# A change to a kernel

A Trainium2 kernel in Tile for eight cores. Each change is traced through the code before it is run; then its result is given, and at the end why.

## The inputs

From the reference program:

~~~python
kernel_name = 'mk_conv_attn_hybrid_d2_conv_nchw256_r2_8e67aa'
~~~

The reference program's inputs, by name, type and shape, before any split over the cores:

~~~text
x: bfloat16 [2, 128, 32, 32]
L0_conv_gn_weight: bfloat16 [128]
L0_conv_gn_bias: bfloat16 [128]
L0_conv_qkv_weight: bfloat16 [384, 128]
L0_conv_out_weight: bfloat16 [128, 128]
L0_conv_out_bias: bfloat16 [128]
L1_attn_Wk: bfloat16 [128, 128]
L1_attn_bk: bfloat16 [128]
L1_attn_Wq: bfloat16 [128, 128]
L1_attn_bq: bfloat16 [128]
L1_attn_Wv: bfloat16 [128, 128]
L1_attn_bv: bfloat16 [128]
L1_attn_Wr: bfloat16 [128, 128]
L1_attn_br: bfloat16 [128]
L1_ffn_Wr: bfloat16 [128, 8]
L1_ffn_br: bfloat16 [8]
L1_ffn_ln_g: bfloat16 [8, 128]
L1_ffn_ln_b: bfloat16 [8, 128]
L1_ffn_W1: bfloat16 [8, 128, 512]
L1_ffn_b1: bfloat16 [8, 512]
L1_ffn_W2: bfloat16 [8, 512, 128]
L1_ffn_b2: bfloat16 [8, 128]
~~~

## The kernel

This version passes the check below.

~~~python
import math
import ml_dtypes
import numpy as np
import concourse.bass as bass
from concourse import mybir
AF = mybir.ActivationFunctionType
ALU = mybir.AluOpType
AX = mybir.AxisListType
BF = mybir.dt.bfloat16
F32 = mybir.dt.float32
I32 = mybir.dt.int32
RG = [list(range(8))]
EPS = 1e-5
SAFE = 1e30
HALF_BITS = int(np.float32(0.5).view(np.int32))
def input_shard_spec():
    return {}
def kernel(tc, ins, outs):
    nc = tc.nc
    out = outs[0]
    PE, ACT, DVE, POOL, SP = (mybir.EngineType.PE, mybir.EngineType.Activation, mybir.EngineType.DVE,
                              mybir.EngineType.Pool, mybir.EngineType.SP)
    eye = np.eye(128, dtype=np.float32)
    hmask = np.kron(np.eye(8), np.ones((16, 16))).astype(np.float32)
    one0 = np.zeros((128, 128), np.float32)
    one0[0, :] = 1.0
    cb = np.concatenate([eye, np.ones((128, 128), np.float32), one0, hmask], axis=1)
    cbf_d = nc.inline_tensor(cb.astype(ml_dtypes.bfloat16), name="cbf")
    gmask = np.kron(np.eye(16), np.full((8, 8), 1.0 / 8)).astype(np.float32)
    hm4 = np.kron(np.eye(4), np.ones((32, 1))).astype(np.float32)
    cfm = np.concatenate([gmask, hm4, hm4 / math.sqrt(128.0), np.full((128, 2), -0.5, np.float32), np.full((128, 1), EPS, np.float32),
                          np.full((128, 5), 1.0, np.float32)], axis=1)
    cf_d = nc.inline_tensor(cfm, name="cf32")
    esel = np.zeros((128, 2, 128), np.float32)
    for e in range(8):
        esel[32 * (e % 4) + e, e // 4, :] = 1.0 / 128
    esel_d = nc.inline_tensor(esel.reshape(128, 256).astype(ml_dtypes.bfloat16), name="esel")
    with (
        tc.sbuf_pool(name="const", bufs=1) as cp,
        tc.sbuf_pool(name="work", bufs=2) as wp,
        tc.psum_pool(name="psT", bufs=4) as psT,
        tc.psum_pool(name="psM", bufs=4) as psM,
        tc.manual_schedule(engines={PE, ACT, DVE, POOL}),
    ):
        def mm_tile(shape, dt=F32):
            return psM.tile(shape, dt, name="mm", tag="mm")
        def bank(shape):
            return psT.tile(shape, F32, name="t", tag="t")
        def nosync(a, b):
            tc.add_manual_dep(a.ins, b.ins.name,
                              mybir.DependencyInfo(mybir.DependencyClass.NoSync, mybir.DependencyReason.DATA),
                              reason="engine order")
        x_sb = [cp.tile([128, 1024], BF, name=f"x{b}") for b in range(2)]
        xv = ins["x"][:].rearrange("b c h w -> b c (h w)")
        cbf = cp.tile([128, 512], BF, name="cbf_sb")
        qkvw = cp.tile([128, 3, 128], BF, name="qkvw")
        rows = cp.tile([32, 128], BF, name="rows")
        rows2 = cp.tile([32, 128], BF, name="rows2")
        row0 = cp.tile([128, 2, 128], BF, name="row0")
        cf = cp.tile([128, 144], F32, name="cf_sb")
        wsm = cp.tile([128, 5, 128], BF, name="wsm")
        w1_sb = cp.tile([128, 8, 512], BF, name="w1_sb")
        w2_sb = cp.tile([128, 8, 512], BF, name="w2_sb")
        xo = cp.tile([128, 2, 128], BF, name="xo")
        esl = cp.tile([128, 2, 128], BF, name="esl")
        b1_sb = cp.tile([128, 512], BF, name="b1_sb")
        wr_sb = cp.tile([128, 8], BF, name="wr_sb")
        fbr = cp.tile([128, 8], BF, name="fbr")
        b2_sb = cp.tile([8, 128], BF, name="b2_sb")
        ez = [cp.tile([128, 4, 2, 48], BF, name=f"ez{b}") for b in range(2)]
        va = [cp.tile([128, 8, 17], BF, name=f"va{b}") for b in range(2)]
        identf = cp.tile([128, 128], F32, name="identf")
        wrf = cp.tile([128, 8], F32, name="wrf")
        V = [cp.tile([128, 8, 4, 33], BF, name=f"v{b}") for b in range(2)]
        ident, onesb, one0b = cbf[:, 0:128], cbf[:, 128:256], cbf[:, 256:384]
        hmask3 = cbf[:, 384:512].rearrange("p (h v) -> p h v", h=8)
        gmaskf, hm4f, hinv, mhalf, epst = cf[:, 0:128], cf[:, 128:132], cf[:, 132:136], cf[:, 136:138], cf[:, 138:139]
        onesf = cf[:, 139:140]
        nc.sync.dma_start(out=x_sb[0][:], in_=xv[0])
        nc.scalar.dma_start(out=cbf[:, 0:128], in_=cbf_d[:, 0:128])
        nc.scalar.dma_start(out=qkvw[:], in_=ins["L0_conv_qkv_weight"][:].rearrange("(t p) c -> p t c", p=128))
        nc.scalar.preload_act_table_set("natural_log_exp_and_others")
        zz = cp.tile([128, 640], BF, name="zz")
        nc.vector.memset(zz[:], 0.0)
        def spin(n):
            w = bank([128, 512])
            for _ in range(n):
                nc.tensor.matmul(w[:], lhsT=zz[:, 0:128], rhs=zz[:, 128:640], start=True, stop=True)
        nc.vector.memset(rows[:], 0.0)
        nc.vector.memset(rows2[:], 0.0)
        nc.vector.memset(row0[:], 0.0)
        nc.sync.dma_start(out=cf[:], in_=cf_d[:])
        for i, n in enumerate(["L0_conv_gn_weight", "L0_conv_gn_bias"]):
            nc.sync.dma_start(out=rows[i : i + 1, :], in_=ins[n][:].unsqueeze(0))
        nc.sync.dma_start(out=x_sb[1][:], in_=xv[1])
        nc.sync.dma_start(out=cbf[:, 128:512], in_=cbf_d[:, 128:512])
        for i, n in enumerate(["L0_conv_out_weight", "L1_attn_Wk", "L1_attn_Wq", "L1_attn_Wv", "L1_attn_Wr"]):
            nc.sync.dma_start(out=wsm[:, i, :], in_=ins[n][:])
        nc.sync.dma_start(out=rows2[8:16, :], in_=ins["L1_ffn_ln_g"][:])
        nc.sync.dma_start(out=rows2[16:24, :], in_=ins["L1_ffn_ln_b"][:])
        nc.sync.dma_start(out=wr_sb[:], in_=ins["L1_ffn_Wr"][:])
        nc.sync.dma_start(out=fbr[:], in_=ins["L1_ffn_br"][:].unsqueeze(0).broadcast_to([128, 8]))
        nc.sync.dma_start(out=b2_sb[:], in_=ins["L1_ffn_b2"][:])
        nc.sync.dma_start(out=esl[:].rearrange("p e t -> p (e t)"), in_=esel_d[:])
        for g in range(4):
            nc.sync.dma_start(out=b1_sb[32 * g : 32 * g + 8, :], in_=ins["L1_ffn_b1"][:])
        for hf in range(2):
            nc.sync.dma_start(out=w1_sb[:, 4 * hf : 4 * hf + 4, :],
                              in_=ins["L1_ffn_W1"][4 * hf : 4 * hf + 4].rearrange("e d h -> d e h"))
        for hf in range(2):
            nc.sync.dma_start(out=w2_sb[:, 4 * hf : 4 * hf + 4, :].rearrange("p e (hc d) -> p e hc d", hc=4),
                              in_=ins["L1_ffn_W2"][4 * hf : 4 * hf + 4].rearrange("e (p hc) d -> p e hc d", hc=4))
        pid = nc.gpsimd.partition_id()
        for i, n in enumerate(["L1_attn_br", "L1_attn_bv"]):
            nc.gpsimd.dma_start(out=rows2[i : i + 1, :], in_=ins[n][:].unsqueeze(0))
        nc.gpsimd.dma_start(out=row0[0:1, 0, :], in_=ins["L0_conv_out_bias"][:].unsqueeze(0))
        nc.gpsimd.dma_start(out=row0[0:1, 1, :], in_=ins["L1_attn_bq"][:].unsqueeze(0))
        for b in range(2):
            nc.gpsimd.tensor_copy(
                out=xo[:, b, :].unsqueeze(2),
                in_=x_sb[b][:].rearrange("p (d j) -> p d j", j=8)[:, :, bass.ds(pid, 1)])
        for b in range(2):
            nc.gpsimd.memset(V[b][:, :, :, 32:33], 1.0)
            nc.gpsimd.memset(ez[b][:], 0.0)
            nc.gpsimd.memset(va[b][:, :, 16:17], 1.0)
        nc.gpsimd.tensor_copy(out=identf[:], in_=ident)
        etile = cp.tile([128, 8], F32, name="etile")
        nc.gpsimd.memset(etile[:], math.e)
        def pool_late():
            nc.gpsimd.tensor_copy(out=wrf[:], in_=wr_sb[:])
        wqkvT = cp.tile([128, 3, 128], BF, name="wqkvT")
        cols = cp.tile([128, 32], F32, name="cols")
        gbb = cp.tile([128, 1], BF, name="gbb")
        beta = cp.tile([128, 2], F32, name="beta")
        def s_w1():
            pt = mm_tile([128, 3, 128], BF)
            for t in range(3):
                nc.tensor.transpose(pt[:, t, :], qkvw[:, t, :], ident)
            nc.scalar.activation(
                out=wqkvT[:].rearrange("c t (n i) -> c n t i", n=4),
                in_=pt[:].rearrange("c t p -> c (t p)").rearrange("c (n t i) -> c n t i", n=4, t=3),
                func=AF.Copy)
            yield
            pt = mm_tile([128, 32], BF)
            nc.tensor.transpose(pt[:], rows[:], ident[0:32, 0:32])
            nc.vector.tensor_copy(out=cols[:], in_=pt[:])
            nc.vector.tensor_copy(out=gbb[:], in_=cols[:, 1:2])
            yield
            pt = mm_tile([128, 2])
            nc.tensor.matmul(pt[:, 0:1], lhsT=wqkvT[:, 0, :], rhs=gbb[:], start=True, stop=True)
            nc.tensor.matmul(pt[:, 1:2], lhsT=wqkvT[:, 2, :], rhs=gbb[:], start=True, stop=True)
            nc.vector.tensor_copy(out=beta[:, 0:2], in_=pt[:])
            yield
        K, Q, XN, PAY, ON, T1, PKQ, ALLP, QT, R2 = ([None, None] for _ in range(10))
        bad = cp.tile([128, 2], F32, name="bad")
        zr = [cp.tile([128, 4], F32, name=f"zr{b}") for b in range(2)]
        PT = [cp.tile([128, 8, 4, 128], BF, name=f"pT{b}") for b in range(2)]
        JUNK = cp.tile([128, 2, 1024], BF, name="junk")
        def s_gn(b):
            mv = wp.tile([128, 2], F32, name="gmv")
            gs = wp.tile([128, 5], F32, name="gs")
            nc.scalar.activation(out=JUNK[:, 0, :], in_=x_sb[b][:], func=AF.Square, accum_out=mv[:, 1:2])
            if b == 1:
                yield
            nc.vector.tensor_scalar(out=JUNK[:, 1, :], in0=x_sb[b][:], scalar1=1.0, scalar2=0.0, op0=ALU.mult, op1=ALU.add,
                                    accum_out=mv[:, 0:1])
            yield
            pg = mm_tile([128, 2])
            nc.tensor.matmul(pg[:], lhsT=gmaskf, rhs=mv[:], start=True, stop=True)
            yield
            nc.vector.tensor_scalar(out=gs[:, 0:2], in0=pg[:], scalar1=1.0 / 1024, scalar2=None, op0=ALU.mult)
            nc.vector.scalar_tensor_tensor(out=gs[:, 2:3], in0=gs[:, 0:1], scalar=gs[:, 0:1], in1=gs[:, 1:2],
                                           op0=ALU.mult, op1=ALU.subtract)
            xno = wp.tile([128, 128], BF, name="xno")
            xn = wp.tile([128, 1024], BF, name="xn")
            q = wp.tile([128, 4, 128], BF, name="q")
            k = wp.tile([128, 1024], BF, name="k")
            K[b], Q[b], XN[b] = k, q, xn
            parts = ((xno[:], xo[:, b, :], 0), (xn[:, 0:512], x_sb[b][:, 0:512], 1), (xn[:, 512:1024], x_sb[b][:, 512:1024], 1))
            if b == 0:
                nc.scalar.activation(out=gs[:, 3:4], in_=gs[:, 2:3], func=AF.Ln, scale=-1.0, bias=epst)
                nc.scalar.activation(out=gs[:, 3:4], in_=gs[:, 3:4], func=AF.Exp, scale=-0.5)
                yield
                nc.vector.tensor_mul(out=gs[:, 3:4], in0=gs[:, 3:4], in1=cols[:, 0:1])
                for o, i, w in parts:
                    nc.vector.tensor_scalar(out=o, in0=i, scalar1=gs[:, 0:1], scalar2=gs[:, 3:4], op0=ALU.subtract, op1=ALU.mult)
            else:
                nc.gpsimd.tensor_scalar(out=gs[:, 3:4], in0=gs[:, 2:3], scalar1=-1.0, scalar2=EPS, op0=ALU.mult, op1=ALU.add)
                nc.gpsimd.tensor_tensor(out=gs[:, 3:4], in0=gs[:, 3:4], in1=mhalf[:, 0:1], op=ALU.pow)
                nc.gpsimd.tensor_tensor(out=gs[:, 3:4], in0=gs[:, 3:4], in1=cols[:, 0:1], op=ALU.mult)
                nc.gpsimd.tensor_scalar(out=gs[:, 4:5], in0=gs[:, 0:1], scalar1=gs[:, 3:4], scalar2=-1.0, op0=ALU.mult, op1=ALU.mult)
                nc.gpsimd.tensor_scalar(out=parts[1][0], in0=parts[1][1], scalar1=gs[:, 3:4], scalar2=gs[:, 4:5], op0=ALU.mult, op1=ALU.add)
                yield
                for o, i, w in (parts[0], parts[2]):
                    nc.vector.tensor_scalar(out=o, in0=i, scalar1=gs[:, 3:4], scalar2=gs[:, 4:5], op0=ALU.mult, op1=ALU.add)
                yield
            ps = []
            for o, i, w in parts[:2]:
                p = mm_tile([128, 512 if w else 128])
                nc.tensor.matmul(p[:], lhsT=wqkvT[:, w, :], rhs=o, start=True, stop=True)
                ps.append(p)
            if b == 0:
                nc.scalar.activation(out=k[:, 0:512], in_=ps[1][:], func=AF.Copy)
            nc.vector.scalar_tensor_tensor(out=q[:], in0=ps[0][:].unsqueeze(1).broadcast_to([128, 4, 128]), scalar=beta[:, 0:1],
                                           in1=hinv.unsqueeze(2).broadcast_to([128, 4, 128]), op0=ALU.add, op1=ALU.mult)
            if b == 1:
                nc.vector.tensor_copy(out=k[:, 0:512], in_=ps[1][:])
            yield
            p = mm_tile([128, 512])
            nc.tensor.matmul(p[:], lhsT=wqkvT[:, 1, :], rhs=xn[:, 512:1024], start=True, stop=True)
            yield
            if b == 0:
                nc.scalar.activation(out=k[:, 512:1024], in_=p[:], func=AF.Copy)
            else:
                nc.vector.tensor_copy(out=k[:, 512:1024], in_=p[:])
            yield
        def s_v(b):
            xn, v = XN[b], V[b]
            for i in range(2):
                pv = mm_tile([128, 4, 128])
                for t in range(4):
                    kt = 4 * i + t
                    nc.tensor.matmul(pv[:, t, :], lhsT=xn[:, 128 * kt : 128 * kt + 128], rhs=wqkvT[:, 2, :],
                                     start=True, stop=True)
                nc.vector.tensor_copy(out=v[:, 4 * i : 4 * i + 4, :, 0:32], in_=pv[:].rearrange("p t (h d) -> p t h d", h=4))
                yield
        def s_t(b):
            k, q = K[b], Q[b]
            for kt in range(8):
                t = bank([128, 4, 128])
                nc.tensor.matmul(t[:], lhsT=k[:, 128 * kt : 128 * kt + 128], rhs=q[:], start=True, stop=True)
                nc.scalar.activation(out=PT[b][:, kt, :, :], in_=t[:], func=AF.Exp)
                yield
        def pv_mm(po, pt_sb, v, kts):
            for kt in kts:
                for h in range(4):
                    nc.tensor.matmul(po[:, h, :], lhsT=pt_sb[:, kt, h, :], rhs=v[:, kt, h, :],
                                     start=(kt == 0 and h == 0), stop=(kt == 7 and h == 3))
        def normalise(po, on, check=None):
            rc = wp.tile([128, 4], F32, name="rc")
            nc.vector.reciprocal(rc[:].unsqueeze(2), po[:, :, 32:33])
            nc.vector.tensor_tensor(out=on[:], in0=po[:, :, 0:32], in1=rc[:].unsqueeze(2).broadcast_to([128, 4, 32]), op=ALU.mult)
            if check is not None:
                nc.vector.tensor_tensor(out=check[:].unsqueeze(2), in0=po[:, :, 32:33], in1=rc[:].unsqueeze(2), op=ALU.max)
        def s_pv(b):
            po = mm_tile([128, 4, 33])
            for i in range(2):
                pv_mm(po, PT[b], V[b], range(4 * i, 4 * i + 4))
                yield
            on = wp.tile([128, 4, 32], BF, name="on")
            normalise(po, on, zr[b])
            ON[b] = on
            yield
        def attn_safe(b, on, sx):
            k, v, q = K[b], V[b], Q[b]
            mpad = wp.tile([128, 4, 32], F32, name="mpad", bufs=1)
            nc.vector.memset(mpad[:], 0.0)
            mh = wp.tile([128, 4, 2], F32, name="mh", bufs=1)
            for h in range(4):
                for i in range(2):
                    nc.tensor.matmul(sx[:], lhsT=q[32 * h : 32 * h + 32, h, :], rhs=k[32 * h : 32 * h + 32, 512 * i : 512 * i + 512],
                                     start=True, stop=True)
                    nc.vector.tensor_reduce(out=mh[:, h, i : i + 1], in_=sx[:], axis=AX.X, op=ALU.max, negate=True)
            nc.vector.tensor_tensor(out=mpad[:, :, 0:1], in0=mh[:, :, 0:1], in1=mh[:, :, 1:2], op=ALU.min)
            nc.tensor.transpose(sx[:, 0:128], mpad[:].rearrange("p h i -> p (h i)"), identf[:])
            mT = wp.tile([128, 128], BF, name="mT", bufs=1)
            nc.vector.tensor_copy(out=mT[:], in_=sx[:, 0:128])
            pt_sb = wp.tile([128, 8, 4, 128], BF, name="pT2", bufs=1)
            t = sx[:].rearrange("p (j q) -> p j q", j=4)
            for h in range(4):
                for i in range(2):
                    nc.tensor.matmul(t, lhsT=onesb[32 * h : 32 * h + 1, :],
                                     rhs=mT[32 * h : 32 * h + 1, :].unsqueeze(1).broadcast_to([1, 4, 128]),
                                     start=True, stop=False)
                    for j in range(4):
                        kt = 4 * i + j
                        nc.tensor.matmul(t[:, j, :], lhsT=k[32 * h : 32 * h + 32, 128 * kt : 128 * kt + 128],
                                         rhs=q[32 * h : 32 * h + 32, h, :], start=False, stop=(j == 3))
                    nc.scalar.activation(out=pt_sb[:, 4 * i : 4 * i + 4, h, :], in_=t, func=AF.Exp)
            po = sx[:, 0:132].rearrange("p (h d) -> p h d", h=4)
            pv_mm(po, pt_sb, v, range(8))
            normalise(po, on)
        wsmT = cp.tile([128, 5, 128], BF, name="wsmT")
        cols2 = cp.tile([128, 32], F32, name="cols2")
        bvb = cp.tile([128, 1], BF, name="bvb")
        dconst = cp.tile([128, 1], F32, name="dconst")
        gd = cp.tile([128, 8], F32, name="gd")
        M = cp.tile([128, 8, 128], BF, name="M")
        wt = cp.tile([128, 8, 512], BF, name="wt")
        woT, wkT, wrT = wsmT[:, 0, :], wsmT[:, 1, :], wsmT[:, 4, :]
        wkqvT = wsmT[:, 1:4, :]
        def s_w2():
            pt = mm_tile([128, 5, 128], BF)
            for t in range(5):
                nc.tensor.transpose(pt[:, t, :], wsm[:, t, :], ident)
            nc.vector.tensor_copy(out=wsmT[:], in_=pt[:])
            yield
            pt = mm_tile([128, 32], BF)
            nc.tensor.transpose(pt[:], rows2[:], ident[0:32, 0:32])
            nc.vector.tensor_copy(out=cols2[:], in_=pt[:])
            nc.vector.tensor_copy(out=bvb[:], in_=cols2[:, 1:2])
            nc.gpsimd.tensor_tensor(out=gd[:], in0=cols2[:, 16:24], in1=cols2[:, 8:16], op=ALU.subtract)
            nc.gpsimd.tensor_scalar(out=gd[:], in0=gd[:], scalar1=1.0 / 128, scalar2=1.0, op0=ALU.mult, op1=ALU.mult)
            for e in range(8):
                nc.gpsimd.tensor_scalar(out=M[:, e, :], in0=ident, scalar1=cols2[:, 8 + e : 9 + e], scalar2=gd[:, e : e + 1],
                                        op0=ALU.mult, op1=ALU.add)
            yield
            pt = mm_tile([128, 1])
            nc.tensor.matmul(pt[:], lhsT=wrT, rhs=bvb[:], start=True, stop=True)
            nc.vector.tensor_add(out=dconst[:], in0=pt[:], in1=cols2[:, 0:1])
            yield
        def s_wf():
            for r in range(2):
                pw = [bank([128, 512]) for _ in range(4)]
                for g in range(4):
                    nc.tensor.matmul(pw[g][:], lhsT=esl[32 * g : 32 * g + 8, r, :], rhs=b1_sb[32 * g : 32 * g + 8, :],
                                     start=True, stop=False)
                yield
                for g in range(4):
                    e = 4 * r + g
                    nc.tensor.matmul(pw[g][:], lhsT=M[:, e, :], rhs=w1_sb[:, e, :], start=False, stop=True)
                    nc.scalar.activation(out=wt[:, e, :], in_=pw[g][:], func=AF.Copy)
                    yield
        def s_chain(b, safe=False):
            pot = mm_tile([128, 128], BF)
            nc.tensor.transpose(pot[:], ON[b][:].rearrange("p h d -> p (h d)"), ident)
            p1 = mm_tile([128, 128])
            nc.tensor.matmul(p1[:], lhsT=xo[:, b, :], rhs=ident, start=True, stop=False)
            nc.tensor.matmul(p1[:], lhsT=one0b, rhs=row0[:, 0, :], start=False, stop=False)
            oT = wp.tile([128, 128], BF, name="oT")
            nc.vector.tensor_scalar(out=oT[:], in0=pot[:], scalar1=beta[:, 1:2], scalar2=None, op0=ALU.add)
            yield
            nc.tensor.matmul(p1[:], lhsT=oT[:], rhs=woT, start=False, stop=True)
            st = wp.tile([128, 6], F32, name="st1")
            nc.vector.bn_stats(st[:], p1[:])
            mv = wp.tile([128, 2], F32, name="mv1")
            nc.vector.bn_aggr(mv[:], st[:])
            rs = wp.tile([128, 1], F32, name="rs1")
            t1 = wp.tile([128, 128], F32, name="t1")
            T1[b] = t1
            if b == 1:
                nc.scalar.activation(out=rs[:], in_=mv[:, 1:2], func=AF.Ln, bias=epst)
                nc.scalar.activation(out=rs[:], in_=rs[:], func=AF.Exp, scale=-0.5)
            else:
                nc.vector.tensor_scalar(out=rs[:], in0=mv[:, 1:2], scalar1=EPS, scalar2=None, op0=ALU.add)
                nc.gpsimd.tensor_tensor(out=rs[:], in0=rs[:], in1=mhalf[:, 0:1], op=ALU.pow)
                nc.vector.tensor_scalar(out=t1[:], in0=p1[:], scalar1=dconst[:, 0:1], scalar2=None, op0=ALU.add)
            yield
            tn = wp.tile([128, 128], BF, name="tn")
            nc.vector.tensor_scalar(out=tn[:], in0=p1[:], scalar1=mv[:, 0:1], scalar2=rs[:, 0:1], op0=ALU.subtract, op1=ALU.mult)
            if b == 1:
                nc.scalar.activation(out=t1[:], in_=p1[:], func=AF.Identity, bias=dconst[:, 0:1])
            yield
            pkT = mm_tile([128, 128])
            pkq = mm_tile([128, 3, 128])
            nc.tensor.matmul(pkq[:], lhsT=tn[:], rhs=wkqvT, start=True, stop=False)
            nc.tensor.matmul(pkq[:, 1, :], lhsT=one0b, rhs=row0[:, 1, :], start=False, stop=not safe)
            PKQ[b] = pkq
            pay = wp.tile([128, 18], F32, name="pay")
            if safe:
                pkT = mm_tile([128, 128])
                nc.tensor.matmul(pkT[:], lhsT=wkT, rhs=tn[:], start=True, stop=True)
                nm = wp.tile([128, 1], BF, name="nm")
                nc.vector.tensor_reduce(out=nm[:], in_=pkT[:], axis=AX.X, op=ALU.max, negate=True)
                dg = wp.tile([128, 128], BF, name="dg")
                nc.vector.tensor_scalar(out=dg[:], in0=ident, scalar1=nm[:, 0:1], scalar2=None, op0=ALU.mult)
                nc.tensor.matmul(pkq[:, 0, :], lhsT=onesb, rhs=dg[:], start=False, stop=True)
                nc.vector.tensor_copy(out=pay[:, 17:18], in_=nm[:])
            nc.vector.tensor_copy(out=va[b][:, :, 0:16], in_=pkq[:, 2, :].rearrange("p (h v) -> p h v", h=8))
            if not safe:
                nc.vector.tensor_reduce(out=pay[:, 17:18], in_=zr[b][:], axis=AX.X, op=ALU.max)
            yield
            nc.scalar.activation(out=ez[b][:, :, :, 0:16],
                                 in_=pkq[:, 0, :].rearrange("p (q s i) -> p q s i", q=4, s=2), func=AF.Exp)
            ezf = ez[b][:].rearrange("p q s i -> p (q s i)")
            pc = mm_tile([128, 17])
            for s in range(2):
                for qd in range(4):
                    nc.tensor.matmul(pc[32 * qd : 32 * qd + 32, :], lhsT=ezf[:, 96 * qd + 32 * s : 96 * qd + 32 * s + 32],
                                     rhs=va[b][:, 2 * qd + s, :], start=(s == 0), stop=(s == 1))
            nc.vector.tensor_copy(out=pay[:, 0:17], in_=pc[:])
            ALLP[b] = xchg(pay)
            yield
        def xchg(pay):
            allp = wp.tile([128, 8, 18], F32, name="allp")
            with tc.collective(replica_groups=RG, shared_outs=[allp[:]], sems=1) as cc:
                (recv,) = cc.sems
                cc.remote_dma_broadcast_einops(allp[:], pay[:], remote_sem=recv, repeat="R p f -> S p R f")
                cc.wait_inc(recv, 16, acquire=[allp[:]])
            return allp
        def s_q(b):
            pkq = PKQ[b]
            qm = wp.tile([128, 8], F32, name="qm")
            q3 = pkq[:, 1, :].rearrange("p (h c) -> p h c", h=8)
            nc.vector.tensor_reduce(out=qm[:].unsqueeze(2), in_=q3, axis=AX.X, op=ALU.max)
            qe = wp.tile([128, 8, 16], F32, name="qe")
            nc.vector.tensor_tensor(out=qe[:], in0=q3, in1=qm[:].unsqueeze(2).broadcast_to([128, 8, 16]), op=ALU.subtract)
            nc.scalar.activation(out=qe[:], in_=qe[:], func=AF.Exp)
            yield
            qs = wp.tile([128, 8], F32, name="qs")
            nc.vector.tensor_reduce(out=qs[:].unsqueeze(2), in_=qe[:], axis=AX.X, op=ALU.add)
            nc.vector.reciprocal(qs[:], qs[:])
            qn = wp.tile([128, 8, 16], BF, name="qn")
            nc.vector.tensor_tensor(out=qn[:], in0=qe[:], in1=qs[:].unsqueeze(2).broadcast_to([128, 8, 16]), op=ALU.mult)
            yield
            pqt = mm_tile([128, 128], BF)
            nc.tensor.transpose(pqt[:], qn[:].rearrange("p h c -> p (h c)"), ident)
            qT = wp.tile([128, 128], BF, name="qT")
            nc.vector.tensor_copy(out=qT[:], in_=pqt[:])
            QT[b] = qT
            yield
        def s_b(b, safe=False):
            allp, qT, t1 = ALLP[b], QT[b], T1[b]
            cs = wp.tile([128, 18], F32, name="cs")
            if safe:
                nM = wp.tile([128, 1], F32, name="nM")
                nc.vector.tensor_reduce(out=nM[:], in_=allp[:, :, 17], axis=AX.X, op=ALU.min)
                w = wp.tile([128, 8], F32, name="w")
                nc.vector.tensor_scalar(out=w[:], in0=allp[:, :, 17], scalar1=-1.0, scalar2=nM[:, 0:1], op0=ALU.mult, op1=ALU.add)
                nc.scalar.activation(out=w[:], in_=w[:], func=AF.Exp)
                cw = wp.tile([128, 8, 17], F32, name="cw")
                nc.vector.tensor_tensor(out=cw[:], in0=allp[:, :, 0:17], in1=w[:].unsqueeze(2).broadcast_to([128, 8, 17]), op=ALU.mult)
                nc.vector.tensor_reduce(out=cs[:, 0:17].unsqueeze(2), in_=cw[:].rearrange("p s v -> p v s"), axis=AX.X, op=ALU.add)
            else:
                nc.vector.tensor_reduce(out=cs[:].unsqueeze(2), in_=allp[:].rearrange("p s v -> p v s"), axis=AX.X, op=ALU.add)
            rz = wp.tile([128, 1], F32, name="rz")
            nc.vector.reciprocal(rz[:], cs[:, 16:17])
            cblk = wp.tile([128, 8, 16], BF, name="cblk")
            nc.vector.scalar_tensor_tensor(out=cblk[:], in0=cs[:, 0:16].unsqueeze(1).broadcast_to([128, 8, 16]), scalar=rz[:, 0:1],
                                           in1=hmask3, op0=ALU.mult, op1=ALU.mult)
            if not safe:
                nc.gpsimd.tensor_tensor(out=bad[:, b : b + 1], in0=cs[:, 16:17], in1=rz[:], op=ALU.add)
                nc.gpsimd.tensor_tensor(out=bad[:, b : b + 1], in0=bad[:, b : b + 1], in1=cs[:, 17:18], op=ALU.add)
            yield
            pa = mm_tile([128, 128])
            nc.tensor.matmul(pa[:], lhsT=cblk[:].rearrange("p h v -> p (h v)"), rhs=qT[:], start=True, stop=True)
            a_sb = wp.tile([128, 128], BF, name="a_sb")
            nc.vector.tensor_copy(out=a_sb[:], in_=pa[:])
            yield
            po2 = mm_tile([128, 128])
            nc.tensor.matmul(po2[:], lhsT=wrT, rhs=a_sb[:], start=True, stop=True)
            t2 = wp.tile([128, 128], F32, name="t2")
            nc.vector.tensor_add(out=t2[:], in0=po2[:], in1=t1[:])
            st = wp.tile([128, 6], F32, name="st2")
            nc.vector.bn_stats(st[:], t2[:])
            mv = wp.tile([128, 2], F32, name="mv2")
            nc.vector.bn_aggr(mv[:], st[:])
            ve = wp.tile([128, 2], F32, name="ve2")
            nc.vector.tensor_scalar(out=ve[:, 0:1], in0=mv[:, 1:2], scalar1=1.0 + EPS, scalar2=EPS * EPS, op0=ALU.mult, op1=ALU.add)
            nc.vector.tensor_scalar(out=ve[:, 1:2], in0=mv[:, 1:2], scalar1=1.0, scalar2=EPS, op0=ALU.mult, op1=ALU.add)
            sc = wp.tile([128, 2], F32, name="sc2")
            if b == 0:
                nc.scalar.activation(out=sc[:], in_=ve[:], func=AF.Ln)
                nc.scalar.activation(out=sc[:], in_=sc[:], func=AF.Exp, scale=-0.5)
            else:
                nc.gpsimd.tensor_tensor(out=sc[:, 0:1], in0=ve[:, 0:1], in1=mhalf[:, 0:1], op=ALU.pow)
                nc.gpsimd.tensor_tensor(out=sc[:, 1:2], in0=ve[:, 1:2], in1=mhalf[:, 0:1], op=ALU.pow)
            yield
            xf = wp.tile([128, 128], BF, name="xf")
            nc.vector.tensor_scalar(out=xf[:], in0=t2[:], scalar1=mv[:, 0:1], scalar2=sc[:, 0:1], op0=ALU.subtract, op1=ALU.mult)
            pxt = mm_tile([128, 128], BF)
            nc.tensor.transpose(pxt[:], xf[:], ident)
            u = wp.tile([128, 128], F32, name="u")
            nc.vector.tensor_scalar(out=u[:], in0=t2[:], scalar1=mv[:, 0:1], scalar2=sc[:, 1:2], op0=ALU.subtract, op1=ALU.mult)
            xT = wp.tile([128, 128], BF, name="xT")
            nc.vector.tensor_scalar(out=xT[:], in0=pxt[:], scalar1=1.0, scalar2=None, op0=ALU.add)
            R2[b] = [t2, u, xT, None, None]
            yield
        def s_r(b):
            t2, u = R2[b][:2]
            put = mm_tile([128, 128])
            nc.tensor.transpose(put[:], u[:], identf[:])
            uT = wp.tile([128, 128], F32, name="uT")
            nc.vector.tensor_copy(out=uT[:], in_=put[:])
            yield
            pl = mm_tile([128, 8])
            nc.tensor.matmul(pl[:], lhsT=uT[:], rhs=wrf[:], start=True, stop=True)
            L = wp.tile([128, 8], F32, name="L")
            nc.vector.tensor_add(out=L[:], in0=pl[:], in1=fbr[:])
            top = wp.tile([128, 8], F32, name="top")
            nc.vector.max(top[:], L[:])
            nb = wp.tile([128, 1], F32, name="nb")
            nc.vector.tensor_scalar(out=nb[:], in0=top[:, 0:1], scalar1=top[:, 1:2], scalar2=-0.5, op0=ALU.add, op1=ALU.mult)
            mk = wp.tile([128, 8], F32, name="mk")
            nc.vector.tensor_scalar(out=mk[:], in0=L[:], scalar1=top[:, 1:2], scalar2=0.5, op0=ALU.is_ge, op1=ALU.mult)
            th = wp.tile([128, 8], F32, name="th")
            nc.scalar.activation(out=th[:], in_=L[:], func=AF.Tanh, bias=nb[:, 0:1])
            yield
            g = wp.tile([128, 8], F32, name="g")
            nc.vector.scalar_tensor_tensor(out=g[:], in0=th[:], scalar=1.0, in1=mk[:], op0=ALU.add, op1=ALU.mult)
            R2[b][3] = g
            pgt = mm_tile([8, 128])
            nc.tensor.transpose(pgt[:], g[:], identf[:])
            gT = wp.tile([8, 128], BF, name="gT")
            nc.vector.tensor_copy(out=gT[:], in_=pgt[:])
            yield
            pb = mm_tile([128, 128])
            nc.tensor.matmul(pb[:], lhsT=gT[:], rhs=b2_sb[:], start=True, stop=True)
            acc = wp.tile([128, 128], F32, name="acc")
            nc.vector.tensor_add(out=acc[:], in0=pb[:], in1=t2[:])
            R2[b][4] = acc
            yield
        HB = {}
        def s_up(b):
            xT = R2[b][2]
            for e in range(8):
                ph = bank([128, 4, 128])
                for hc in range(4):
                    nc.tensor.matmul(ph[:, hc, :], lhsT=wt[:, e, :].rearrange("c (p hc) -> c hc p", hc=4)[:, hc, :], rhs=xT[:],
                                     start=True, stop=True)
                hb = wp.tile([128, 4, 128], BF, name="hb", bufs=6)
                nc.scalar.activation(out=hb[:], in_=ph[:], func=AF.Gelu)
                HB[b, e] = hb
                yield
        OB = [None, None]
        def s_dn(b):
            for e in range(8):
                g, acc = R2[b][3:5]
                py = mm_tile([128, 128])
                for hc in range(4):
                    nc.tensor.matmul(py[:], lhsT=HB[b, e][:, hc, :], rhs=w2_sb[:, e, 128 * hc : 128 * hc + 128],
                                     start=(hc == 0), stop=(hc == 3))
                if e < 7:
                    nc.vector.scalar_tensor_tensor(out=acc[:], in0=py[:], scalar=g[:, e : e + 1], in1=acc[:], op0=ALU.mult, op1=ALU.add)
                else:
                    ob = wp.tile([128, 128], BF, name="ob")
                    nc.vector.scalar_tensor_tensor(out=ob[:], in0=py[:], scalar=g[:, e : e + 1], in1=acc[:], op0=ALU.mult, op1=ALU.add)
                    OB[b] = ob
                yield
        def s_out(b):
            pf = mm_tile([128, 128], BF)
            nc.tensor.transpose(pf[:], OB[b][:], ident)
            fin = wp.tile([128, 128], BF, name="fin")
            nc.vector.tensor_copy(out=fin[:], in_=pf[:])
            allx = wp.tile([128, 8, 128], BF, name="allx")
            with tc.collective(replica_groups=RG, shared_outs=[allx[:]], sems=1) as cc:
                (recv,) = cc.sems
                cc.remote_dma_broadcast_einops(allx[:], fin[:], remote_sem=recv, repeat="R p f -> S p R f")
                cc.wait_inc(recv, 16, acquire=[allx[:]])
            yield
            fo = wp.tile([128, 128, 8], BF, name="fo")
            od = out[b].rearrange("c h w -> c (h w)")
            for i in range(2):
                o, a = fo[:, 64 * i : 64 * i + 64, :].rearrange("p d j -> p j d"), allx[:, :, 64 * i : 64 * i + 64]
                if i == 0 or b == 0:
                    nc.vector.tensor_copy(out=o, in_=a)
                else:
                    nc.scalar.activation(out=o, in_=a, func=AF.Copy)
                nc.sync.dma_start(out=od[:, 512 * i : 512 * i + 512], in_=fo[:, 64 * i : 64 * i + 64, :].rearrange("p d j -> p (d j)"))
            yield
        def s_flag():
            pf = mm_tile([1, 2])
            nc.tensor.matmul(pf[:], lhsT=onesf, rhs=bad[:], start=True, stop=True)
            fs = cp.tile([1, 2], F32, name="fs")
            nc.vector.tensor_copy(out=fs[:], in_=pf[:])
            fl = cp.tile([1, 1], F32, name="fl")
            nc.vector.tensor_scalar(out=fl[:], in0=fs[:, 0:1], scalar1=fs[:, 1:2], scalar2=SAFE, op0=ALU.add, op1=ALU.is_le)
            FLAG.append(fl)
            yield
            FLAG.append(nc.values_load(FLAG[0][:].bitcast(I32)))
            yield
        FLAG = []
        def s_safe():
            with tc.If(FLAG[1] < HALF_BITS):
                for b in range(2):
                    on = wp.tile([128, 4, 32], BF, name="on")
                    sx = mm_tile([128, 512])
                    attn_safe(b, on, sx)
                    ON[b] = on
                    for stage in (s_chain(b, True), s_q(b), s_b(b, True), s_r(b)):
                        for _ in stage:
                            pass
                    up, dn = s_up(b), s_dn(b)
                    for _ in range(8):
                        next(up), next(dn)
                    for _ in s_out(b):
                        pass
            yield
        live = {}
        def go(*names):
            for n in names:
                n, _, c = n.partition("*")
                if n not in live:
                    f, a = n.rstrip("01"), n[len(n.rstrip("01")):]
                    live[n] = globals_[f](int(a)) if a else globals_[f]()
                for _ in range(int(c or 1)):
                    next(live[n], None)
        globals_ = dict(gn=s_gn, w=s_w1, v=s_v, fl=s_flag, safe=s_safe, t=s_t, pv=s_pv, ww=s_w2, wf=s_wf, ch=s_chain, q=s_q, b=s_b,
                        r=s_r, up=s_up, dn=s_dn, out=s_out)
        spin(8)
        go("gn0", "w", "w", "gn0", "gn0", "w")
        spin(5)
        go("gn1", "gn1", "gn0", "gn1", "gn0*2", "t0*4", "gn1", "gn1", "t0", "v0", "gn1", "t0*2", "gn1", "v0", "t0", "gn1", "pv0", "t1*3")
        go("pv0", "ww", "t1", "pv0", "ww", "ww", "ch0", "t1", "v1", "ch0", "t1", "v1", "t1*2", "ch0", "pv1", "ch0")
        pool_late()
        go("pv1", "ch0", "pv1", "ch1", "q0", "ch1", "wf", "q0", "ch1", "wf", "q0", "ch1", "ch1", "wf", "q1", "wf", "b0", "q1", "wf", "b0", "wf", "q1", "wf")
        go("b0", "wf*3", "b0", "r0")
        nc.scalar.preload_act_table_set("gelu_and_others")
        go("b1", "up0", "r0", "up0", "b1", "r0", "up0", "r0", "dn0", "b1", "up0", "dn0", "b1", "up0", "dn0", "fl", "up0", "dn0")
        go("up0", "dn0", "fl", "r1", "up0", "dn0", "r1", "up1", "dn0", "r1", "up1", "dn0", "r1", "up1")
        go("dn1", "up1", "out0", "dn1", "up1", "dn1", "up1", "dn1", "up1", "dn1", "up1", "dn1", "dn1", "dn1", "out1", "out0", "out1", "safe")
        assert all(next(g, None) is None for g in live.values())
~~~

## The check

Each version is built for the chip and then run in the instruction-level simulator with its race detector on. The run must end, and the outputs must be finite and agree with the reference within bounds. A version can fail by a data race, a semaphore race, a deadlock, NaN or inf, wrong values, a read of memory that it has not written, or a refusal by the build. The simulator fills memory that was never written with NaN and refuses most reads of bytes that still belong to an earlier tile. Tile gives a tile its slot at its first write; tiles of one tag take their slots in the order in which the code first writes them, while other ready work may be reordered; a deadlock over slots is found when the kernel is built.

## Change 1, to the kernel above

~~~diff
--- before.py
+++ after.py
@@ -53,7 +53,7 @@
         x_sb = [cp.tile([128, 1024], BF, name=f"x{b}") for b in range(2)]
         xv = ins["x"][:].rearrange("b c h w -> b c (h w)")
         cbf = cp.tile([128, 512], BF, name="cbf_sb")
-        qkvw = cp.tile([128, 3, 128], BF, name="qkvw")
+        qkvw = cp.tile([32, 4, 3, 128], BF, name="qkvw")
         rows = cp.tile([32, 128], BF, name="rows")
         rows2 = cp.tile([32, 128], BF, name="rows2")
         row0 = cp.tile([128, 2, 128], BF, name="row0")
@@ -78,7 +78,7 @@
         onesf = cf[:, 139:140]
         nc.sync.dma_start(out=x_sb[0][:], in_=xv[0])
         nc.scalar.dma_start(out=cbf[:, 0:128], in_=cbf_d[:, 0:128])
-        nc.scalar.dma_start(out=qkvw[:], in_=ins["L0_conv_qkv_weight"][:].rearrange("(t p) c -> p t c", p=128))
+        nc.scalar.dma_start(out=qkvw[:], in_=ins["L0_conv_qkv_weight"][:].rearrange("(n t d) c -> d n t c", n=4, t=3))
         nc.scalar.preload_act_table_set("natural_log_exp_and_others")
         zz = cp.tile([128, 640], BF, name="zz")
         nc.vector.memset(zz[:], 0.0)
@@ -128,37 +128,40 @@
         nc.gpsimd.memset(etile[:], math.e)
         def pool_late():
             nc.gpsimd.tensor_copy(out=wrf[:], in_=wr_sb[:])
-        wqkvT = cp.tile([128, 3, 128], BF, name="wqkvT")
+        G = cp.tile([128, 4, 128], BF, name="G")
+        wvT = cp.tile([128, 128], BF, name="wvT")
         cols = cp.tile([128, 32], F32, name="cols")
         gbb = cp.tile([128, 1], BF, name="gbb")
-        beta = cp.tile([128, 2], F32, name="beta")
+        beta = cp.tile([128, 1], F32, name="beta")
+        INV = 1.0 / math.sqrt(128.0)
         def s_w1():
-            pt = mm_tile([128, 3, 128], BF)
-            for t in range(3):
-                nc.tensor.transpose(pt[:, t, :], qkvw[:, t, :], ident)
-            nc.scalar.activation(
-                out=wqkvT[:].rearrange("c t (n i) -> c n t i", n=4),
-                in_=pt[:].rearrange("c t p -> c (t p)").rearrange("c (n t i) -> c n t i", n=4, t=3),
-                func=AF.Copy)
+            pgm = mm_tile([128, 4, 128])
+            for h in range(4):
+                nc.tensor.matmul(pgm[:, h, :], lhsT=qkvw[:, h, 0, :], rhs=qkvw[:, h, 1, :], start=True, stop=True)
+            pt = mm_tile([128, 4, 32], BF)
+            for h in range(4):
+                nc.tensor.transpose(pt[:, h, :], qkvw[:, h, 2, :], ident[0:32, 0:32])
+            nc.scalar.activation(out=wvT[:], in_=pt[:].rearrange("c h d -> c (h d)"), func=AF.Copy)
             yield
             pt = mm_tile([128, 32], BF)
             nc.tensor.transpose(pt[:], rows[:], ident[0:32, 0:32])
             nc.vector.tensor_copy(out=cols[:], in_=pt[:])
-            nc.vector.tensor_copy(out=gbb[:], in_=cols[:, 1:2])
-            yield
-            pt = mm_tile([128, 2])
-            nc.tensor.matmul(pt[:, 0:1], lhsT=wqkvT[:, 0, :], rhs=gbb[:], start=True, stop=True)
-            nc.tensor.matmul(pt[:, 1:2], lhsT=wqkvT[:, 2, :], rhs=gbb[:], start=True, stop=True)
-            nc.vector.tensor_copy(out=beta[:, 0:2], in_=pt[:])
-            yield
-        K, Q, XN, PAY, ON, T1, PKQ, ALLP, QT, R2 = ([None, None] for _ in range(10))
+            yield
+            nc.vector.tensor_scalar(out=G[:], in0=pgm[:], scalar1=INV, scalar2=None, op0=ALU.mult)
+            nc.gpsimd.tensor_copy(out=gbb[:], in_=cols[:, 1:2])
+            yield
+            pt = mm_tile([128, 1])
+            nc.tensor.matmul(pt[:], lhsT=wvT[:], rhs=gbb[:], start=True, stop=True)
+            nc.vector.tensor_copy(out=beta[:], in_=pt[:])
+            yield
+        QK, XN, ON, T1, PKQ, ALLP, QT, R2 = ([None, None] for _ in range(8))
         bad = cp.tile([128, 2], F32, name="bad")
         zr = [cp.tile([128, 4], F32, name=f"zr{b}") for b in range(2)]
         PT = [cp.tile([128, 8, 4, 128], BF, name=f"pT{b}") for b in range(2)]
         JUNK = cp.tile([128, 2, 1024], BF, name="junk")
         def s_gn(b):
             mv = wp.tile([128, 2], F32, name="gmv")
-            gs = wp.tile([128, 5], F32, name="gs")
+            gs = wp.tile([128, 6], F32, name="gs")
             nc.scalar.activation(out=JUNK[:, 0, :], in_=x_sb[b][:], func=AF.Square, accum_out=mv[:, 1:2])
             if b == 1:
                 yield
@@ -173,46 +176,41 @@
                                            op0=ALU.mult, op1=ALU.subtract)
             xno = wp.tile([128, 128], BF, name="xno")
             xn = wp.tile([128, 1024], BF, name="xn")
-            q = wp.tile([128, 4, 128], BF, name="q")
-            k = wp.tile([128, 1024], BF, name="k")
-            K[b], Q[b], XN[b] = k, q, xn
-            parts = ((xno[:], xo[:, b, :], 0), (xn[:, 0:512], x_sb[b][:, 0:512], 1), (xn[:, 512:1024], x_sb[b][:, 512:1024], 1))
+            qk = wp.tile([128, 4, 128], BF, name="qk")
+            QK[b], XN[b] = qk, xn
+            half = [(xn[:, 512 * i : 512 * i + 512], x_sb[b][:, 512 * i : 512 * i + 512]) for i in range(2)]
             if b == 0:
                 nc.scalar.activation(out=gs[:, 3:4], in_=gs[:, 2:3], func=AF.Ln, scale=-1.0, bias=epst)
                 nc.scalar.activation(out=gs[:, 3:4], in_=gs[:, 3:4], func=AF.Exp, scale=-0.5)
                 yield
-                nc.vector.tensor_mul(out=gs[:, 3:4], in0=gs[:, 3:4], in1=cols[:, 0:1])
-                for o, i, w in parts:
-                    nc.vector.tensor_scalar(out=o, in0=i, scalar1=gs[:, 0:1], scalar2=gs[:, 3:4], op0=ALU.subtract, op1=ALU.mult)
+                nc.vector.tensor_scalar(out=gs[:, 3:4], in0=gs[:, 3:4], scalar1=cols[:, 0:1], scalar2=None, op0=ALU.mult)
+                nc.vector.scalar_tensor_tensor(out=gs[:, 4:5], in0=gs[:, 0:1], scalar=gs[:, 3:4], in1=cols[:, 1:2],
+                                               op0=ALU.mult, op1=ALU.subtract)
+                nc.vector.tensor_scalar(out=xno[:], in0=xo[:, b, :], scalar1=gs[:, 3:4], scalar2=gs[:, 4:5], op0=ALU.mult, op1=ALU.subtract)
+                nc.vector.tensor_scalar(out=half[0][0], in0=half[0][1], scalar1=gs[:, 0:1], scalar2=gs[:, 3:4],
+                                        op0=ALU.subtract, op1=ALU.mult)
             else:
                 nc.gpsimd.tensor_scalar(out=gs[:, 3:4], in0=gs[:, 2:3], scalar1=-1.0, scalar2=EPS, op0=ALU.mult, op1=ALU.add)
                 nc.gpsimd.tensor_tensor(out=gs[:, 3:4], in0=gs[:, 3:4], in1=mhalf[:, 0:1], op=ALU.pow)
                 nc.gpsimd.tensor_tensor(out=gs[:, 3:4], in0=gs[:, 3:4], in1=cols[:, 0:1], op=ALU.mult)
                 nc.gpsimd.tensor_scalar(out=gs[:, 4:5], in0=gs[:, 0:1], scalar1=gs[:, 3:4], scalar2=-1.0, op0=ALU.mult, op1=ALU.mult)
-                nc.gpsimd.tensor_scalar(out=parts[1][0], in0=parts[1][1], scalar1=gs[:, 3:4], scalar2=gs[:, 4:5], op0=ALU.mult, op1=ALU.add)
-                yield
-                for o, i, w in (parts[0], parts[2]):
-                    nc.vector.tensor_scalar(out=o, in0=i, scalar1=gs[:, 3:4], scalar2=gs[:, 4:5], op0=ALU.mult, op1=ALU.add)
-                yield
-            ps = []
-            for o, i, w in parts[:2]:
-                p = mm_tile([128, 512 if w else 128])
-                nc.tensor.matmul(p[:], lhsT=wqkvT[:, w, :], rhs=o, start=True, stop=True)
-                ps.append(p)
+                nc.gpsimd.tensor_tensor(out=gs[:, 5:6], in0=gs[:, 4:5], in1=cols[:, 1:2], op=ALU.add)
+                nc.gpsimd.tensor_scalar(out=half[0][0], in0=half[0][1], scalar1=gs[:, 3:4], scalar2=gs[:, 4:5], op0=ALU.mult, op1=ALU.add)
+                yield
+                nc.vector.tensor_scalar(out=xno[:], in0=xo[:, b, :], scalar1=gs[:, 3:4], scalar2=gs[:, 5:6], op0=ALU.mult, op1=ALU.add)
+                nc.vector.tensor_scalar(out=half[1][0], in0=half[1][1], scalar1=gs[:, 3:4], scalar2=gs[:, 4:5], op0=ALU.mult, op1=ALU.add)
+            yield
+            p = mm_tile([128, 4, 128])
+            for h in range(4):
+                nc.tensor.matmul(p[:, h, :], lhsT=G[:, h, :], rhs=xno[:], start=True, stop=True)
             if b == 0:
-                nc.scalar.activation(out=k[:, 0:512], in_=ps[1][:], func=AF.Copy)
-            nc.vector.scalar_tensor_tensor(out=q[:], in0=ps[0][:].unsqueeze(1).broadcast_to([128, 4, 128]), scalar=beta[:, 0:1],
-                                           in1=hinv.unsqueeze(2).broadcast_to([128, 4, 128]), op0=ALU.add, op1=ALU.mult)
-            if b == 1:
-                nc.vector.tensor_copy(out=k[:, 0:512], in_=ps[1][:])
-            yield
-            p = mm_tile([128, 512])
-            nc.tensor.matmul(p[:], lhsT=wqkvT[:, 1, :], rhs=xn[:, 512:1024], start=True, stop=True)
-            yield
-            if b == 0:
-                nc.scalar.activation(out=k[:, 512:1024], in_=p[:], func=AF.Copy)
+                nc.scalar.activation(out=qk[:, 0:2, :], in_=p[:, 0:2, :], func=AF.Copy)
+                nc.vector.tensor_copy(out=qk[:, 2:4, :], in_=p[:, 2:4, :])
+                yield
+                nc.vector.tensor_scalar(out=half[1][0], in0=half[1][1], scalar1=gs[:, 0:1], scalar2=gs[:, 3:4],
+                                        op0=ALU.subtract, op1=ALU.mult)
             else:
-                nc.vector.tensor_copy(out=k[:, 512:1024], in_=p[:])
+                nc.vector.tensor_copy(out=qk[:], in_=p[:])
             yield
         def s_v(b):
             xn, v = XN[b], V[b]
@@ -220,15 +218,15 @@
                 pv = mm_tile([128, 4, 128])
                 for t in range(4):
                     kt = 4 * i + t
-                    nc.tensor.matmul(pv[:, t, :], lhsT=xn[:, 128 * kt : 128 * kt + 128], rhs=wqkvT[:, 2, :],
+                    nc.tensor.matmul(pv[:, t, :], lhsT=xn[:, 128 * kt : 128 * kt + 128], rhs=wvT[:],
                                      start=True, stop=True)
                 nc.vector.tensor_copy(out=v[:, 4 * i : 4 * i + 4, :, 0:32], in_=pv[:].rearrange("p t (h d) -> p t h d", h=4))
                 yield
         def s_t(b):
-            k, q = K[b], Q[b]
+            xn, qk = XN[b], QK[b]
             for kt in range(8):
                 t = bank([128, 4, 128])
-                nc.tensor.matmul(t[:], lhsT=k[:, 128 * kt : 128 * kt + 128], rhs=q[:], start=True, stop=True)
+                nc.tensor.matmul(t[:], lhsT=xn[:, 128 * kt : 128 * kt + 128], rhs=qk[:], start=True, stop=True)
                 nc.scalar.activation(out=PT[b][:, kt, :, :], in_=t[:], func=AF.Exp)
                 yield
         def pv_mm(po, pt_sb, v, kts):
@@ -252,13 +250,13 @@
             ON[b] = on
             yield
         def attn_safe(b, on, sx):
-            k, v, q = K[b], V[b], Q[b]
+            xn, v, qk = XN[b], V[b], QK[b]
             mpad = wp.tile([128, 4, 32], F32, name="mpad", bufs=1)
             nc.vector.memset(mpad[:], 0.0)
             mh = wp.tile([128, 4, 2], F32, name="mh", bufs=1)
             for h in range(4):
                 for i in range(2):
-                    nc.tensor.matmul(sx[:], lhsT=q[32 * h : 32 * h + 32, h, :], rhs=k[32 * h : 32 * h + 32, 512 * i : 512 * i + 512],
+                    nc.tensor.matmul(sx[:], lhsT=qk[:, h, :], rhs=xn[:, 512 * i : 512 * i + 512],
                                      start=True, stop=True)
                     nc.vector.tensor_reduce(out=mh[:, h, i : i + 1], in_=sx[:], axis=AX.X, op=ALU.max, negate=True)
             nc.vector.tensor_tensor(out=mpad[:, :, 0:1], in0=mh[:, :, 0:1], in1=mh[:, :, 1:2], op=ALU.min)
@@ -274,8 +272,7 @@
                                      start=True, stop=False)
                     for j in range(4):
                         kt = 4 * i + j
-                        nc.tensor.matmul(t[:, j, :], lhsT=k[32 * h : 32 * h + 32, 128 * kt : 128 * kt + 128],
-                                         rhs=q[32 * h : 32 * h + 32, h, :], start=False, stop=(j == 3))
+                        nc.tensor.matmul(t[:, j, :], lhsT=xn[:, 128 * kt : 128 * kt + 128], rhs=qk[:, h, :], start=False, stop=(j == 3))
                     nc.scalar.activation(out=pt_sb[:, 4 * i : 4 * i + 4, h, :], in_=t, func=AF.Exp)
             po = sx[:, 0:132].rearrange("p (h d) -> p h d", h=4)
             pv_mm(po, pt_sb, v, range(8))
@@ -328,7 +325,7 @@
             nc.tensor.matmul(p1[:], lhsT=xo[:, b, :], rhs=ident, start=True, stop=False)
             nc.tensor.matmul(p1[:], lhsT=one0b, rhs=row0[:, 0, :], start=False, stop=False)
             oT = wp.tile([128, 128], BF, name="oT")
-            nc.vector.tensor_scalar(out=oT[:], in0=pot[:], scalar1=beta[:, 1:2], scalar2=None, op0=ALU.add)
+            nc.vector.tensor_scalar(out=oT[:], in0=pot[:], scalar1=beta[:, 0:1], scalar2=None, op0=ALU.add)
             yield
             nc.tensor.matmul(p1[:], lhsT=oT[:], rhs=woT, start=False, stop=True)
             st = wp.tile([128, 6], F32, name="st1")
@@ -449,12 +446,8 @@
             nc.vector.tensor_scalar(out=ve[:, 0:1], in0=mv[:, 1:2], scalar1=1.0 + EPS, scalar2=EPS * EPS, op0=ALU.mult, op1=ALU.add)
             nc.vector.tensor_scalar(out=ve[:, 1:2], in0=mv[:, 1:2], scalar1=1.0, scalar2=EPS, op0=ALU.mult, op1=ALU.add)
             sc = wp.tile([128, 2], F32, name="sc2")
-            if b == 0:
-                nc.scalar.activation(out=sc[:], in_=ve[:], func=AF.Ln)
-                nc.scalar.activation(out=sc[:], in_=sc[:], func=AF.Exp, scale=-0.5)
-            else:
-                nc.gpsimd.tensor_tensor(out=sc[:, 0:1], in0=ve[:, 0:1], in1=mhalf[:, 0:1], op=ALU.pow)
-                nc.gpsimd.tensor_tensor(out=sc[:, 1:2], in0=ve[:, 1:2], in1=mhalf[:, 0:1], op=ALU.pow)
+            nc.gpsimd.tensor_tensor(out=sc[:, 0:1], in0=ve[:, 0:1], in1=mhalf[:, 0:1], op=ALU.pow)
+            nc.gpsimd.tensor_tensor(out=sc[:, 1:2], in0=ve[:, 1:2], in1=mhalf[:, 0:1], op=ALU.pow)
             yield
             xf = wp.tile([128, 128], BF, name="xf")
             nc.vector.tensor_scalar(out=xf[:], in0=t2[:], scalar1=mv[:, 0:1], scalar2=sc[:, 0:1], op0=ALU.subtract, op1=ALU.mult)
@@ -587,16 +580,16 @@
                     next(live[n], None)
         globals_ = dict(gn=s_gn, w=s_w1, v=s_v, fl=s_flag, safe=s_safe, t=s_t, pv=s_pv, ww=s_w2, wf=s_wf, ch=s_chain, q=s_q, b=s_b,
                         r=s_r, up=s_up, dn=s_dn, out=s_out)
-        spin(8)
-        go("gn0", "w", "w", "gn0", "gn0", "w")
-        spin(5)
-        go("gn1", "gn1", "gn0", "gn1", "gn0*2", "t0*4", "gn1", "gn1", "t0", "v0", "gn1", "t0*2", "gn1", "v0", "t0", "gn1", "pv0", "t1*3")
-        go("pv0", "ww", "t1", "pv0", "ww", "ww", "ch0", "t1", "v1", "ch0", "t1", "v1", "t1*2", "ch0", "pv1", "ch0")
+        spin(7)
+        go("gn0", "w", "w", "gn0", "gn0", "w", "gn1", "gn0")
+        spin(3)
+        go("gn0", "t0*2", "gn1", "gn0", "t0*2", "gn1", "gn1", "v0", "t0", "w", "t0", "t0", "gn1", "v0", "gn1", "t0", "t1*2", "ww", "pv0", "t1")
+        go("ww", "t1", "pv0", "pv0", "t1", "v1", "ch0", "t1", "ww", "ch0", "t1", "v1", "ch0", "t1")
         pool_late()
-        go("pv1", "ch0", "pv1", "ch1", "q0", "ch1", "wf", "q0", "ch1", "wf", "q0", "ch1", "ch1", "wf", "q1", "wf", "b0", "q1", "wf", "b0", "wf", "q1", "wf")
-        go("b0", "wf*3", "b0", "r0")
+        go("pv1", "ch0", "pv1", "pv1", "ch1", "ch0", "ch1", "wf*2", "ch1", "q0", "ch1", "wf", "ch1", "q0", "wf", "q1", "q0", "b0")
         nc.scalar.preload_act_table_set("gelu_and_others")
-        go("b1", "up0", "r0", "up0", "b1", "r0", "up0", "r0", "dn0", "b1", "up0", "dn0", "b1", "up0", "dn0", "fl", "up0", "dn0")
-        go("up0", "dn0", "fl", "r1", "up0", "dn0", "r1", "up1", "dn0", "r1", "up1", "dn0", "r1", "up1")
-        go("dn1", "up1", "out0", "dn1", "up1", "dn1", "up1", "dn1", "up1", "dn1", "up1", "dn1", "dn1", "dn1", "out1", "out0", "out1", "safe")
+        go("wf", "b0", "wf", "q1", "b0", "wf", "q1", "wf", "b0", "wf", "wf")
+        go("r0", "up0", "b1", "r0", "up0", "b1", "r0", "up0", "b1", "r0", "up0", "dn0", "b1", "up0", "dn0", "r1", "up0", "dn0")
+        go("up0", "dn0", "r1", "up0", "dn0", "r1", "up1", "dn0", "r1", "up1", "dn0", "fl", "up1")
+        go("dn0", "dn1", "up1", "out0", "dn1", "up1", "dn1", "up1", "fl", "dn1", "up1", "dn1", "up1", "dn1", "dn1", "dn1", "out1", "out0", "out1", "safe")
         assert all(next(g, None) is None for g in live.values())
~~~

### Trace

1. The hunks, in order.
 - `qkvw` becomes [32,4,3,128], and its DMA uses "(n t d) c -> d n t c".
 - `wqkvT` becomes `G` [128,4,128] and `wvT`; `beta` shrinks to one column; `s_w1` has four steps and a `pgm` tile on tag "mm".
 - `s_gn`: `k` and `q` give way to `qk`, and `gs` has six columns.
 - `s_v`, `s_t` and `attn_safe` read `wvT`, `xn` and `qk`.
 - `s_chain` reads `beta[:, 0:1]`.
 - `s_b` uses Pool `pow` for both batches.
 - The spin counts and `go` lists change, and the gelu preload moves earlier.

2. Weight layout. The old copy viewed the 384 columns as (n t i) with n=4, t=3, i=32, so weight row n·96+t·32+i is head n, kind t. The new DMA puts that row at partition i, slot [n,t]. The same rows are selected. The source strides for n and t are 12288 and 4096 elements, and the partition comes from dim 0. The tile is fully written.

3. `G` by shape. `lhsT=qkvw[:, h, 0, :]` and `rhs=qkvw[:, h, 1, :]` have K=32 and give out[c,c'] = Σd Wq[d,c]·Wk[d,c']. `pgm` is 4·128·4 = 2048 bytes, one bank. Four `start=True` matmuls clear written-bits in the bank, but none adds to an earlier one, and their columns are disjoint, so data stay. Then `lhsT=G[:, h, :], rhs=xno[:]` gives [c', token], and `lhsT=xn[...]` with `rhs=qk[:]` gives keys × (head, token), the old layout of `PT`. INV equals the old `hinv` scale of 1/√128.

4. Is the query bias lost with `beta[:, 0:1]` of the old form? Old q added Wq·bias. Now batch 0 has gs4 = mean·g − bias and xno = x·g − gs4 = (x−mean)g + bias. Batch 1 has gs5 = −mean·g + bias and xno = x·g + gs5. Both put the bias into xno before `G`. Keys carry no bias, as before. The V bias is `wvT`ᵀ·gbb, used as `beta[:, 0:1]` in `s_chain`. The values agree, up to where bf16 rounding happens (G instead of q and k).

5. `wvT`: four transposes of [32,128] with `ident[0:32,0:32]` fill [128,4,32] BF at 64-byte offsets, an aligned unit-step form. The output column order h·32+d matches the V split "(h d)".

6. Generator counts, batch 0: yields after the sums, `pg`, Exp, the common yield, the qk copy, and half 1: six. Calls: gn0 in first list four times, second list twice. At call 4 `cols` is needed; `w` call 2 wrote it. At call 5 `G` is needed; `w` call 3 wrote it before. `t0*2` (kt 0,1) reads half 0, written in call 4. Half 1 is written in call 6; the next `t0*2` is kt 2,3 and the fifth `t0` is kt 4, after it. `v0` first takes kt 0–3.

7. Batch 1: yields after Square, sums, `pg`, the Pool block, the common yield, end: six. Calls: one plus five. Call 5 writes xno and half 1, call 6 writes `qk`, then `t1*2` reads. The Pool block writes half 0 in call 4. Nothing is read early.

8. Later counts. `w` four calls, and `beta` (fourth) precedes `ch0`. `t1`: 2+1+5 = 8. `ww` three, with `dconst` (third) before `ch0` call 2. `wf`: 2+1+1+6 = 10, all before `up0`. `q0` three, before `b0` call 1 fetches `QT[0]`. `q1` call 3 precedes `b1`. `b0` 1+3, `b1` four, `r1` four before `dn1`; `bad` complete at `b1` call 1 before `fl`. `dn0`: 3+4+1 = 8; `dn1` 8. The final assert cannot fail, since a yield also gives None.

9. Could tag "mm" with four slots deadlock? Take the strictest case, where tile i waits for tile i−4, in first-write order: pgm, wvT pt, cols pt, pg0, then p0. p0 needs pgm free; `nc.vector.tensor_scalar(out=G[:], in0=pgm[:]...` stands in `w` call 3, earlier than gn0 call 5. Next pg1, pv, beta pt, pv, p1(gn1), ww pt, `po`, ww pt, pv, pot, `p1`. `p1` needs `po`, read in pv0 call 3, before `ch0`. Then ww, pv, po(b1), pkq0 on the old p1 slot, whose last readers are in ch0 call 3. pot, p1(b1), pc follow; pkq1 needs pkq0, whose last reader is `q0` call 1, emitted just before `ch1` call 4. po2 needs pkq1, read in `q1` call 1, before. Later tiles outside `s_safe` are consumed within their step. `pkT` without safe is never written, so takes no slot. No wait points forward.

10. Tag "t": `t1` is finished before `wf` opens four banks, and the second round's banks are opened after the first round's copies. Tag "hb" has six slots: at `up1` call 3 eleven are written and seven consumed, four outstanding. The peak stays below six.

11. Is there a bank conflict in `qk[:, 0:2, :]` on ScalarE beside `qk[:, 2:4, :]` on VectorE? Both read one bank of `p`, and the Trainium skill's PSUM page counts two reading engines as a collision. The tile framework serializes a same-bank pair of two engines within a tensor, so the two copies are ordered. The `qk` halves are disjoint in SBUF.

12. Operands. Pool reads `cols`, `gs`, `mhalf`, `ve` and `x_sb`, all SBUF, none PSUM. `gbb` moved to Pool, from `cols`. VectorE's `G` has one PSUM input. In `s_b`, `sc` columns 0 and 1 are both written by `pow` with −0.5, as the Ln/Exp pair gave.

13. Activation tables: after the gelu preload come Copy, Gelu and Tanh; `ch1`'s Ln/Exp and `q1`'s Exp come before it. `s_b`'s Ln/Exp is gone.

14. `attn_safe`: `lhsT=qk[:, h, :]`, `rhs=xn[...]` contract 128 rows and give tokens × keys. The K=1 matmul at row 32h is followed by K=128 into the same bank; a full-height tile shares that row group, and `s_wf` has the same 8-row then 128-row shape. No old name (`K`, `Q`, `wqkvT`, `parts`) is read anywhere.

15. Space: +2304 (qkvw), +512 (G, wvT), −4096 (k, two slots), so smaller. `fl` call 2 now falls after `out0`'s exchange; its inputs `bad` and `fl` were emitted earlier, and every core has the same order.

16. No fault was found. The riskiest new access is `pgm`, held from `w` call 1 to call 3 across a four-slot tag, closed by the `G` copy standing before gn0's `p`. The residual doubt is bf16 rounding of `G`. The forecast is a pass.

Verdict before the run: it passes the check (chance of passing: 89 in 100).

### Result

The version passed the check.

## Why change 1 passed

A near version read memory that it had not written, or went out of bounds:

~~~text
concourse.bass_interp.WorkerFailure: Worker process crashed during simulation: 1 (exit code 1), 2 (exit code 1), 3 (exit code 1), 4 (exit code 1), 5 (exit code 1), 6 (exit code 1), 7 (exit code 1), 8 (exit code 1)
Worker 1 raised RuntimeError: Attempt to read data for sbuf tensor dconst_197 (id: 47) accessed memory that's uninitialized
(The other workers' errors are in this exception's `raised`, and on stderr.)
~~~

From that version to this one:

~~~diff
--- before.py
+++ after.py
@@ -585,5 +585,5 @@
         spin(3)
         go("gn0", "t0*2", "gn1", "gn0", "t0*2", "gn1", "gn1", "v0", "t0", "w", "t0", "t0", "gn1", "v0", "gn1", "t0", "t1*2", "ww", "pv0", "t1")
-        go("ww", "t1", "pv0", "pv0", "t1", "v1", "ch0", "t1", "v1", "ch0", "t1", "ww", "ch0", "t1")
+        go("ww", "t1", "pv0", "pv0", "t1", "v1", "ch0", "t1", "ww", "ch0", "t1", "v1", "ch0", "t1")
         pool_late()
         go("pv1", "ch0", "pv1", "pv1", "ch1", "ch0", "ch1", "wf*2", "ch1", "q0", "ch1", "wf", "ch1", "q0", "wf", "q1", "q0", "b0")
~~~

The near version broke at `dconst`. In `s_chain(0)` the second step, not the third, reads it: `nc.vector.tensor_scalar(out=t1[:], in0=p1[:], scalar1=dconst[:, 0:1], ...)` stands before the second yield. Its only writer is the third step of `s_w2`, `nc.vector.tensor_add(out=dconst[:], in0=pt[:], ...)`. The rule, from the code and the message, is that a generator's step must be called after the step that writes what it reads; program order decides whether a read finds a written tile.

In the passing line `"v1", "ch0", "t1", "ww", "ch0"`, the third `ww` stands before the second `ch0`. One `ww` is in the previous list and one opens this list, so this is the third.

The near version has `"v1", "ch0", "t1", "v1", "ch0", "t1", "ww", "ch0"`: its third `ww` follows the second `ch0`. The message names `dconst_197` as uninitialized, which ties to that swap of `"ww"` and `"v1"`, the only difference. The moved `v1` stays safe: the second `v1` still precedes the `pv1` calls in the next list.

On a chip. No chip run of this version is shown, and a pass in the simulator leaves that open.

The trace in hindsight. The forecast was right. Step 8 decided it: "`dconst` (third) before `ch0` call 2" is exactly the order that the near version breaks. Its counts hold on recount: `ww` 3, `t1` 3+5 = 8, `wf` 4+6 = 10, `dn0` 3+4+1 = 8.

Step 13 is false in one clause: "after the gelu preload come Copy, Gelu and Tanh". `s_safe` is emitted last and also holds `Exp` (`attn_safe`, `s_chain`, `s_q`, `s_b`) and, for batch 1, `Ln`. It runs only under `tc.If`.

Step 14 closes the one-row then full-height matmul partly by the like shape in `s_wf`; whether the fallback arm ran is not printed.

The pass settles step 16's doubt about bf16 rounding of `G` for the values checked.

To carry over. When calls of step-wise generators are reordered, find which numbered step reads each shared tile on each batch branch, and check that the writer's numbered step is called earlier. Here batch 0 reads `dconst` one step before batch 1 does.
